# Cross-attention transformer block with layer norms, masked softmax and GELU MLP

A Trainium2 kernel in raw Bass, and a series of changes to it. Each change is traced through the code, then its result is given.

The 2048 tokens are handled as eight groups of 256, and `step(a, b, c)` pipelines three of them: a goes through the first layer norm and the k, q and v products, b through attention, and c through the second half of its projection, the MLP and the store. Each engine runs its own copy of `first_step` and `step`, and `run_steps` (on the sync queue, code of its own) emits them for groups 0 to 7, the middle ones in a `Fori` loop that takes two groups per trip. The tensor engine multiplies into PSUM banks, the scalar, vector and GPSIMD engines split operands into high and low parts and do norms, softmax and GELU, and the sync queue loads, stacks and stores. Buffers such as `x_in`, `k_stack`, `q_stack`, `xb` and `hb` have two slots, chosen by group parity. Counting semaphores order the engines; `Group.count` and `Group.loads` turn a group number into the threshold to wait for.

## The inputs

The reference program's inputs, by name, type and shape:

~~~text
x: float32 [32, 64, 256]
ctx_2048: float32 [32, 64, 256]
mask_BxS2_bf1: bool [32, 64]
L0_xattn_ln1_w: float32 [256]
L0_xattn_ln1_b: float32 [256]
L0_xattn_q_w: float32 [256, 256]
L0_xattn_q_b: float32 [256]
L0_xattn_k_w: float32 [256, 256]
L0_xattn_k_b: float32 [256]
L0_xattn_v_w: float32 [256, 256]
L0_xattn_v_b: float32 [256]
L0_xattn_cproj_w: float32 [256, 256]
L0_xattn_cproj_b: float32 [256]
L0_xattn_ln2_w: float32 [256]
L0_xattn_ln2_b: float32 [256]
L0_xattn_fc_w: float32 [256, 1024]
L0_xattn_fc_b: float32 [1024]
L0_xattn_proj_w: float32 [1024, 256]
L0_xattn_proj_b: float32 [256]
~~~

## The kernel

This version passes the check below. Parts that the changes do not touch are left out, as marked.

~~~python
from contextlib import ExitStack
import numpy as np
import concourse.bass as bass
from concourse import mybir
F32 = mybir.dt.float32
F32R = mybir.dt.float32r
BF16 = mybir.dt.bfloat16
U8 = mybir.dt.uint8
ALU = mybir.AluOpType
ACT = mybir.ActivationFunctionType
AX = mybir.AxisListType
P = 128
B, S, D, H = 32, 64, 256, 16
HD = D // H
INNER = 4 * D
N = B * S
KC = D // P
MB = INNER // P
GT = 256
TT = GT // P
G = N // GT
BG = GT // S
HP = H // 2
EPS = 1e-5
SCALE = 1.0 / float(np.sqrt(np.float32(HD)))
MASKED = -(2.0 ** 100)
PARTS = 3
Q_SLOTS = (0, 0, 0, 1, 1, 2)
K_SLOTS = (0, 1, 2, 0, 1, 0)
MASK_ROW = HD * len(Q_SLOTS)
LOADS_Q = len(Q_SLOTS)
LOADS_K = len(K_SLOTS) + 1
FC_CHUNKS = MB // 2
LOOPED = True
PAIR_OF_ONES = float(np.array([0x3F803F80], np.uint32).view(np.float32)[0])
COLS = {"ln1_w": 0, "ln1_b": 2, "q_b": 4, "k_b": 6, "v_b": 8, "ln2_w": 10, "ln2_b": 12, "fc_b": 14}
N_COLS = 14 + MB
def head_pos(h):
    return (h % 8) * 2 + h // 8
class Group:
    def __init__(self, j, c):
        self.j, self.c = j, c
        self.slot = c % 2
    def count(self, per_group, k=0):
        const = per_group * self.c + k
        if isinstance(self.j, int):
            return 2 * per_group * self.j + const
        return self.j * (2 * per_group) + const
    def loads(self, per_load, before=0):
        const = per_load * (self.c // 2 + 1 - before)
        if isinstance(self.j, int):
            return per_load * self.j + const
        return self.j * per_load + const
    def start(self):
        return self.count(GT)
def wait(eng, sem, value):
    if isinstance(value, int) and value <= 0:
        return
    eng.wait_ge(sem, value)
def build(nc, x, ctx_t, mask, cols, cproj_b, proj_b, q_w, k_w, v_w, cproj_w, fc_w, proj_w, out):
# ... lines 61 to 64 left out
    with ExitStack() as stack:
        def sb(name, shape, dt=F32):
            return stack.enter_context(nc.sbuf_tensor(name, shape, dt))
        def psum(name, shape, dt=F32):
            return stack.enter_context(nc.psum_tensor(name, shape, dt))
        def sem(name):
            return stack.enter_context(nc.semaphore(name))
# ... lines 72 to 224 left out
        def set_stack(eng, s, stacks, word):
            eng.memset(stacks[s][MASK_ROW:P, :, :].rearrange("p h t -> p (h t)").bitcast(F32), word) \
               .then_inc(stacks_set[s], 1)
        def first_full(c):
            return c.c == 0 and isinstance(c.j, int)
        def mlp_out(t, last):
            return bank7[:, 0, :, :].rearrange("p k t -> p (k t)") if t and last else bank6[:, t, :]
        def run_steps(eng, first_step, step, first=3, last=G - 2):
            first_step(Group(0, 0))
            step(Group(0, 1), Group(0, 0), None)
            for i in range(1, first):
                step(Group(0, i + 1), Group(0, i), Group(0, i - 1))
            if LOOPED:
                with eng.Fori(0, (last - first + 1) // 2) as j:
                    for c in range(2):
                        step(Group(j, c + first + 1), Group(j, c + first), Group(j, c + first - 1))
            else:
                for i in range(first, last + 1):
                    step(Group(0, i + 1), Group(0, i), Group(0, i - 1))
            for i in range(last + 1, G + 1):
                step(Group(0, i + 1) if i + 1 < G else None, Group(0, i) if i < G else None, Group(0, i - 1))
        @block.sync
        def _(sp):
# ... lines 248 to 256 left out
            def stack_mask(g):
                sp.dma_start(k_stack[g.slot][MASK_ROW:MASK_ROW + 1, :, :],
                             mask_row[0:1, bass.ds(g.start(), GT)].unsqueeze(1).broadcast_to([1, H, GT])) \
                  .then_inc(k_stacked[g.slot], 16)
            def stack_k(g):
                stack_up(g, "k", K_SLOTS, k_stack, k_stacked, (k_lead, k_second, k_third))
            def stack_q(g):
                stack_up(g, "q", Q_SLOTS, q_stack, q_stacked, (q_lead, q_second, q_third))
            def first_step(a):
                stack_k(a)
                sp.wait_ge(stacks_set[0], 1)
                sp.wait_ge(mask_ready, 1)
                stack_mask(a)
                stack_q(a)
            def step(a, b, c, ahead=True):
                if a is not None:
                    if c is None:
                        sp.wait_ge(stacks_set[1], 2)
                    wait(sp, shifted, a.count(4, -4))
                    stack_mask(a)
                    stack_k(a)
                    stack_q(a)
                    if ahead:
                        load_x(Group(a.j, a.c + 1))
                        load_ctx(Group(a.j, a.c + 1))
                if c is not None and b is not None:
                    sp.wait_ge(y_made, c.count(1, 1))
                    sp.dma_start(out_rows[:, bass.ds(c.count(TT), TT), :], y[c.slot][:]).then_inc(stored[c.slot], 16)
                if b is None:
                    for t in range(TT):
                        sp.wait_ge(y_made, c.count(1, 1 + t))
                        sp.dma_start(out_rows[:, c.count(TT, t), :], y[c.slot][:, t, :]).then_inc(stored[c.slot], 16)
            def load_x(g):
                wait(sp, z_made, g.count(1, -1))
                wait(sp, xb_made, g.count(1, -1))
                sp.dma_start(x_in[g.slot][:], x_rows[:, bass.ds(g.count(TT), TT), :]).then_inc(x_loaded[g.slot], 16)
            def load_ctx(g):
                wait(sp, ctx_split, g.count(1, -1))
                sp.dma_start(ctx_in[g.slot][:],
                             ctx_v[:, :, bass.ds(g.start(), GT)]).then_inc(ctx_loaded[g.slot], 16)
            def load_w(name, dst, w):
                sp.dma_start(dst[:], w.rearrange("(k p) n -> p k n", p=P)).then_inc(w_loaded[name], 16)
            load_ctx(Group(0, 0))
            load_w("k", w_raw["k"], k_w)
            load_x(Group(0, 0))
            load_w("v", w_raw["v"], v_w)
            sp.dma_start(col[:], cols[:, :]).then_inc(col_loaded, 16)
            load_w("q", w_raw["q"], q_w)
            sp.dma_start(mask_u8[:], mask.rearrange("(a n) -> a n", a=1)).then_inc(mask_loaded, 16)
# ... lines 306 to 327 left out
        def _(pool):
            gp = nc.gpsimd
            gp.memset(ident[:], 0.0).then_inc(idents_zeroed, 1)
            gp.memset(ident_b[:], 0.0).then_inc(idents_zeroed, 1)
            gp.memset(power[:], -0.5)
            pool.wait_ge(idents_zeroed, 2)
            for t in (ident, ident_b):
                gp.affine_select(out=t[:], in_=t[:], compare_op=ALU.not_equal, fill=1.0, base=0,
                                 pattern=[[-1, P]], channel_multiplier=1).then_inc(idents_ready, 1)
            def set_select():
                gp.memset(select[:], 0.0).then_inc(select_set, 1)
                for k in range(PARTS):
                    pool.wait_ge(select_set, 1 + k)
                    gp.affine_select(out=select[:], in_=select[:], compare_op=ALU.not_equal, fill=1.0, base=-H * k,
                                     pattern=[[-2, HP], [-1, 2], [0, S]], channel_multiplier=1) \
                      .then_inc(select_set, 1)
            def rest_of_ctx(a):
                pool.wait_ge(ctx_loaded[a.slot], a.loads(16))
                wait(pool, v_made, a.count(1))
                pool.wait_ge(ctx_high, a.count(1, 1))
                gp.tensor_tensor(ctx_lo[:], ctx_in[a.slot][:], ctx_hi[:].bitcast(F32),
                                 ALU.subtract).then_inc(ctx_split, 1)
            def scale_1(a):
                pool.wait_ge(var1_made, a.count(1, 1))
                wait(pool, z_made, a.count(1))
                gp.tensor_tensor(rs1[:], ve1[:], power[:], ALU.pow).then_inc(rs1_made, 1)
            def x_and_bias(a):
                pool.wait_ge(x_loaded[a.slot], a.loads(16))
                wait(pool, hid_made, a.count(2, -2))
                gp.tensor_tensor(xb[a.slot][:], x_in[a.slot][:],
                                 c_bias[:].unsqueeze(1).broadcast_to([P, TT, D]), ALU.add).then_inc(xb_made, 1)
            def set_stacks(s, before):
                pool.wait_ge(before, 1)
                set_stack(gp, s, k_stack, 0.0)
                set_stack(gp, s, q_stack, PAIR_OF_ONES)
                pool.wait_ge(stacks_set[s], 2)
            def first_step(a):
                set_select()
                pool.wait_ge(idents_ready, 2)
                scale_1(a)
                set_stacks(0, rs1_made)
                gp.memset(v_bd[0][:], 0.0).then_inc(v_zeroed, 1)
                third(a, "k", k_second, k_stacked, 16 * LOADS_K, k_third)
                gp.memset(v_bd[1][:], 0.0).then_inc(v_zeroed, 1)
                third(a, "q", q_second, q_stacked, 16 * LOADS_Q, q_third)
                set_stacks(1, q_third)
            def step(a, b, c):
                if a is not None:
                    rest_of_ctx(a)
                    scale_1(a)
                if c is None:
                    pool.wait_ge(bias_ready, 2)
                    x_and_bias(b)
                if c is not None:
                    if b is not None:
                        row_scale(c, 1)
                    keep_hidden(c, 0)
                    keep_hidden(c, 1)
                if a is not None:
                    third(a, "k", k_second, k_stacked, 16 * LOADS_K, k_third)
                    x_and_bias(a)
                if b is not None and c is not None:
                    rest_of_o(b, 0)
                if a is not None:
                    third(a, "q", q_second, q_stacked, 16 * LOADS_Q, q_third)
                if b is not None:
                    if c is None:
                        rest_of_o(b, 0)
                    rest_of_o(b, 1)
                    row_scale(b, 0)
                if b is not None and a is None:
                    row_scale(b, 1)
            def third(g, n, second, stacked, per_load, made):
                pool.wait_ge(second, g.count(1, 1))
                before = Group(g.j, g.c - 1)
                if not (isinstance(g.j, int) and g.c == 0):
                    wait(pool, stacked[before.slot], before.loads(per_load))
                gp.tensor_tensor(part[n, 2][:], rest[n][:], part[n, 1][:], ALU.subtract).then_inc(made, 1)
            def row_scale(g, p):
                pool.wait_ge(var2_made, g.count(2, p + 1))
                gp.tensor_tensor(rs2[:, p:p + 1], ve2[:, p:p + 1], power[:, 0:1], ALU.pow).then_inc(rs2_made, 1)
            def keep_hidden(g, p):
                pool.wait_ge(hid_made, g.count(2, p + 1))
                if p == 0:
                    wait(pool, y_made, g.count(1, -1))
                gp.tensor_tensor(hb[g.slot][:, p, :], hid[:, p, :], pb_rows[:], ALU.add).then_inc(hb_made, 1)
            def rest_of_o(g, p):
                pool.wait_ge(o_high, g.count(2, p + 1))
                wait(pool, projected, g.count(2, p))
                gp.tensor_tensor(o_lo[:], o[:], o_hi[:].bitcast(F32), ALU.subtract).then_inc(o_split, 1)
            run_steps(pool, first_step, step)
        @block.scalar
        def _(act):
            sc = nc.scalar
            def fetch_table(func):
                sc.activation(table_scratch[:], power[0:1, 0:1], func)
            def lead(g, n, made, bank, bias, stacked, per_load, first):
                act.wait_ge(made, g.count(1, 1))
                before = Group(g.j, g.c - 1)
                if not (isinstance(g.j, int) and g.c == 0):
                    wait(act, stacked[before.slot], before.loads(per_load))
                for m in range(KC):
                    last = sc.activation(part[n, 0][:, m, :], bank[:, m, :], ACT.Identity, bias=bias[:, m:m + 1])
                last.then_inc(first, 1)
            def second(g, n, left, made):
                act.wait_ge(left, g.count(1, 1))
                sc.copy(part[n, 1][:], rest[n][:]).then_inc(made, 1)
            def keep_maxima(g, p):
                act.wait_ge(n_turned, g.count(2, p + 1))
                wait(act, shifted, g.count(4, 2 * p))
                sc.copy(n_t[:], n_t_ps).then_inc(n_kept, 1)
            def exp(g, p):
                wait(act, weighed, g.count(2, p - 1))
                for s in range(2):
                    act.wait_ge(shifted, g.count(4, 2 * p + s + 1))
                    sc.activation(probs[p][:, 4 * s:4 * s + 4, :, :],
                                  scores[:, s, :].rearrange("p (h b q) -> p h b q", h=4, b=2),
                                  ACT.Exp, scale=SCALE).then_inc(exped, 1)
            def o_lead(g, p):
                act.wait_ge(o_made, g.count(2, p + 1))
                wait(act, projected, g.count(2, p))
                sc.copy(o_hi[:], o[:]).then_inc(o_high, 1)
            def chunk(g, m):
                act.wait_ge(fc_made, g.count(4, m + 1))
                for h in range(2):
                    last = sc.activation(gelu[:, 2 * m + h, :], fc_bank[m][:, h, :], ACT.Gelu_apprx_tanh,
                                         bias=fc_bias[:, 2 * m + h:2 * m + h + 1])
                last.then_inc(gelued, 1)
            def high(dst, src, count):
                sc.copy(dst[:], src[:]).then_inc(count, 1)
            def high_of_ctx(a):
                act.wait_ge(ctx_loaded[a.slot], a.loads(16))
                wait(act, v_made, a.count(1))
                high(ctx_hi, ctx_in[a.slot], ctx_high)
            def keep_even_v(a, zeroed=False):
                act.wait_ge(v_made, a.count(1, 1))
                if zeroed:
                    act.wait_ge(v_zeroed, 2)
                wait(act, weighed, a.count(2, -2))
                for par in range(2):
                    last = sc.copy(
                        v_bd[a.slot][S * par:S * par + S, :, :, par, :]
                        .rearrange("p (t b) h d -> p t b h d", b=2)[:, :, 0, :, :],
                        bank6[0:S, :, :].rearrange("p t (h w d) -> p t h w d", w=2, d=HD)[:, :, :, par, :])
                last.then_inc(v_even_kept, 1)
            def high_of_z(a):
                act.wait_ge(z_turned, a.count(1, 1))
                wait(act, q_made, a.count(1))
                high(z_hi, bank1, z_high)
            def lead_k(a):
                lead(a, "k", k_made, bank0, col[:, COLS["k_b"]:COLS["k_b"] + KC], k_stacked, 16 * LOADS_K, k_lead)
            def lead_q(a):
                lead(a, "q", q_made, bank1, q_bias, q_stacked, 16 * LOADS_Q, q_lead)
            def first_step(a):
                act.wait_ge(w_loaded["k"], 16)
                high(w_hi["k"], w_raw["k"], w_high)
                high_of_ctx(a)
                act.wait_ge(w_loaded["q"], 16)
                act.wait_ge(col_loaded, 16)
                for k in range(KC):
                    w1 = col[:, COLS["ln1_w"] + k:COLS["ln1_w"] + k + 1]
                    last = sc.activation(w_hi["q"][:, k, :], w_raw["q"][:, k, :], ACT.Copy, scale=w1)
                last.then_inc(w_high, 1)
                act.wait_ge(w_loaded["v"], 16)
                high(w_hi["v"], w_raw["v"], w_high)
                high_of_z(a)
                lead_k(a)
                second(a, "k", k_left, k_second)
                act.wait_ge(bias_ready, 1)
                lead_q(a)
                second(a, "q", q_left, q_second)
                keep_even_v(a, zeroed=True)
                act.wait_ge(w_loaded["c"], 16)
                high(w_hi["c"], w_raw["c"], w_high)
                act.wait_ge(w_loaded["fc"], 16)
                for k in range(KC):
                    w2 = col[:, COLS["ln2_w"] + k:COLS["ln2_w"] + k + 1]
                    sc.activation(fc_hi[:, k, :], fc_raw[:, k, :], ACT.Copy, scale=w2).then_inc(w_high, 1)
                act.wait_ge(idents_ready, 2)
            def step(a, b, c):
                if a is not None:
                    high_of_ctx(a)
                if b is not None:
                    fetch_table(ACT.Exp)
                if c is None:
                    act.wait_ge(w_loaded["proj"], 16)
                    high(proj_hi, proj_raw, w_high)
                    lead_k(a)
                if b is not None:
                    keep_maxima(b, 0)
                if a is not None and c is not None:
                    lead_k(a)
                if b is not None:
                    exp(b, 0)
                if a is not None:
                    high_of_z(a)
                    second(a, "k", k_left, k_second)
                if c is None:
                    lead_q(a)
                if b is not None:
                    keep_maxima(b, 1)
                if c is None:
                    second(a, "q", q_left, q_second)
                if c is not None:
                    act.wait_ge(z2_turned, c.count(1, 1))
                    wait(act, fc_made, c.count(4))
                    high(z2_hi, bank0, z2_high)
                if b is not None:
                    exp(b, 1)
                if c is not None:
                    fetch_table(ACT.Gelu_apprx_tanh)
                if a is not None:
                    keep_even_v(a, zeroed=c is None)
                if a is not None and c is not None:
                    lead_q(a)
                if c is not None:
                    if first_full(c):
                        act.wait_ge(bias_ready, 3)
                    chunk(c, 0)
                if a is not None and c is not None:
                    second(a, "q", q_left, q_second)
                if b is not None:
                    o_lead(b, 0)
                if c is not None:
                    chunk(c, 1)
                    chunk(c, 2)
                if b is not None:
                    o_lead(b, 1)
                if c is not None:
                    chunk(c, 3)
            run_steps(act, first_step, step)
        @block.vector
        def _(dve):
            ve = nc.vector
            def rest_of_w(name, count):
                dve.wait_ge(w_high, count)
                ve.tensor_tensor(w_lo[name][:], w_raw[name][:], w_hi[name][:].bitcast(F32),
                                 ALU.subtract).then_inc(w_split, 1)
            def carry_wait():
                ve.memset(wait_carrier[:], 0.0)
            def maxima(g, p):
                dve.wait_ge(scored, g.count(2, p + 1))
                ve.reduce_max(mx[:], scores[:, :, :].rearrange("p s (h k) -> p (s h) k", k=S),
                              AX.X).then_inc(maxed, 1)
                dve.wait_ge(maxed, g.count(2, p + 1))
                wait(dve, n_turned, g.count(2, p))
                ve.tensor_scalar(n_parts[:, 0, :], mx[:], -1.0, None, ALU.mult).then_inc(n_lead, 1)
                dve.wait_ge(n_lead, g.count(2, p + 1))
                ve.scalar_tensor_tensor(n_rest[:], mx[:], -1.0, n_parts[:, 0, :],
                                        ALU.mult, ALU.subtract).then_inc(n_left, 1)
                dve.wait_ge(n_left, g.count(2, p + 1))
                ve.tensor_copy(n_parts[:, 1, :], n_rest[:]).then_inc(n_second, 1)
                dve.wait_ge(n_second, g.count(2, p + 1))
                ve.tensor_tensor(n_parts[:, 2, :], n_rest[:], n_parts[:, 1, :], ALU.subtract).then_inc(n_split, 1)
            def hidden(g, p):
                bank = (bank1, bank5)[p]
                dve.wait_ge(projected, g.count(2, p + 1))
                dve.wait_ge(xb_made, g.count(1, 1))
                wait(dve, hb_made, g.count(2, p - 1))
                ve.tensor_tensor(hid[:, p, :], bank[:, 0, :], xb[g.slot][:, p, :], ALU.add).then_inc(hid_made, 1)
                dve.wait_ge(hid_made, g.count(2, p + 1))
                ve.bn_stats(st2[:, p, :], hid[:, p, :]).then_inc(st2_made, 1)
                dve.wait_ge(st2_made, g.count(2, p + 1))
                carry_wait()
                ve.bn_aggr(mv2[:, p, :], st2[:, p, :]).then_inc(mv2_made, 1)
                dve.wait_ge(mv2_made, g.count(2, p + 1))
                ve.tensor_scalar(ve2[:, p:p + 1], mv2[:, p, 1:2], EPS, None, ALU.add).then_inc(var2_made, 1)
            def normal2(g, p):
                dve.wait_ge(rs2_made, g.count(2, p + 1))
                wait(dve, z2_turned, g.count(1))
                ve.tensor_scalar(z2[:, p, :], hid[:, p, :], mv2[:, p, 0:1], rs2[:, p:p + 1],
                                 ALU.subtract, ALU.mult).then_inc(z2_made, 1)
            def left(g, n, lead, bank, bias, second, rest_made):
                dve.wait_ge(lead, g.count(1, 1))
                wait(dve, second, g.count(1))
                for m in range(KC):
                    last = ve.scalar_tensor_tensor(rest[n][:, m, :], bank[:, m, :], bias[:, m:m + 1],
                                                   part[n, 0][:, m, :], ALU.add, ALU.subtract)
                last.then_inc(rest_made, 1)
            def outputs(g, p):
                dve.wait_ge(weighed, g.count(2, p + 1))
                ve.reciprocal(recip[:], bank7[:, 1, :, :]).then_inc(recip_made, 1)
                dve.wait_ge(recip_made, g.count(2, p + 1))
                wait(dve, o_split, g.count(2, p))
                ve.tensor_tensor(o[:], bank7[:, 0, :, :], recip[:], ALU.mult).then_inc(o_made, 1)
            def parts_of(g, m):
                dve.wait_ge(gelued, g.count(4, m + 1))
                wait(dve, mlp_made, g.count(1))
                ve.tensor_copy(g_hi[:, 2 * m:2 * m + 2, :], gelu[:, 2 * m:2 * m + 2, :]).then_inc(g_high, 1)
                dve.wait_ge(g_high, g.count(4, m + 1))
                ve.tensor_tensor(g_lo[:, 2 * m:2 * m + 2, :], gelu[:, 2 * m:2 * m + 2, :],
                                 g_hi[:, 2 * m:2 * m + 2, :].bitcast(F32), ALU.subtract).then_inc(g_split, 1)
            def stats1(a):
                dve.wait_ge(x_loaded[a.slot], a.loads(16))
                for t in range(TT):
                    last = ve.bn_stats(st1[:, t, :], x_in[a.slot][:, t, :])
                last.then_inc(st1_made, 1)
            def variance1(a):
                dve.wait_ge(st1_made, a.count(1, 1))
                carry_wait()
                for t in range(TT):
                    last = ve.bn_aggr(mv1[:, t, :], st1[:, t, :])
                last.then_inc(mv1_made, 1)
                dve.wait_ge(mv1_made, a.count(1, 1))
                ve.tensor_scalar(ve1[:], mv1[:, :, 1], EPS, None, ALU.add).then_inc(var1_made, 1)
            def normal1(a):
                dve.wait_ge(rs1_made, a.count(1, 1))
                wait(dve, z_turned, a.count(1))
                for t in range(TT):
                    last = ve.tensor_scalar(z[:, t, :], x_in[a.slot][:, t, :], mv1[:, t, 0:1], rs1[:, t:t + 1],
                                            ALU.subtract, ALU.mult)
                last.then_inc(z_made, 1)
            def left_k(a):
                left(a, "k", k_lead, bank0, col[:, COLS["k_b"]:COLS["k_b"] + KC], k_third, k_left)
            def left_q(a):
                left(a, "q", q_lead, bank1, q_bias, q_third, q_left)
# ... lines 644 to 652 left out
            def rest_of_z(a):
                dve.wait_ge(z_high, a.count(1, 1))
                wait(dve, q_made, a.count(1))
                ve.tensor_tensor(z_lo[:], bank1[:], z_hi[:].bitcast(F32), ALU.subtract).then_inc(z_split, 1)
            def first_step(a):
                rest_of_w("k", 1)
                dve.wait_ge(ctx_high, 1)
                ve.tensor_tensor(ctx_lo[:], ctx_in[0][:], ctx_hi[:].bitcast(F32), ALU.subtract).then_inc(ctx_split, 1)
                stats1(a)
                variance1(a)
                dve.wait_ge(col_loaded, 16)
                ve.tensor_copy(vb_rep[:], col[:, COLS["v_b"]:COLS["v_b"] + KC].unsqueeze(2)
                               .broadcast_to([P, KC, P])).then_inc(vb_repeated, 1)
                ve.memset(ones_bd[:], 0.0).then_inc(ones_zeroed, 1)
                dve.wait_ge(ones_zeroed, 1)
                for w in range(2):
                    ve.memset(ones_bd[S * w:S * w + S, w, :], 1.0).then_inc(ones_ready, 1)
                normal1(a)
                dve.wait_ge(w_high, 2)
                for k in range(KC):
                    w1 = col[:, COLS["ln1_w"] + k:COLS["ln1_w"] + k + 1]
                    last = ve.scalar_tensor_tensor(w_lo["q"][:, k, :], w_raw["q"][:, k, :], w1,
                                                   w_hi["q"][:, k, :].bitcast(F32), ALU.mult, ALU.subtract)
                last.then_inc(w_split, 1)
                dve.wait_ge(mask_loaded, 16)
                ve.tensor_scalar(mask_row[:], mask_u8[:], 1.0, -MASKED, ALU.subtract,
                                 ALU.mult).then_inc(mask_ready, 1)
                rest_of_z(a)
                left_k(a)
                rest_of_w("v", 3)
                dve.wait_ge(bias_summed, 1)
                ve.tensor_tensor(q_bias[:], bank7[:, 0, 0, 0:KC], col[:, COLS["q_b"]:COLS["q_b"] + KC],
                                 ALU.add).then_inc(bias_ready, 1)
                left_q(a)
                dve.wait_ge(v_zeroed, 2)
                keep_odd_v(a)
                dve.wait_ge(bias_summed, 2)
                dve.wait_ge(rows_loaded, 32)
                ve.tensor_tensor(c_bias[:], bank5[:, 0, :], cb_rows[:], ALU.add).then_inc(bias_ready, 1)
                rest_of_w("c", 4)
                for k in range(KC):
                    w2 = col[:, COLS["ln2_w"] + k:COLS["ln2_w"] + k + 1]
                    dve.wait_ge(w_high, 5 + k)
                    ve.scalar_tensor_tensor(fc_lo[:, k, :], fc_raw[:, k, :], w2, fc_hi[:, k, :].bitcast(F32),
                                            ALU.mult, ALU.subtract).then_inc(w_split, 1)
            def step(a, b, c):
                if a is not None:
                    stats1(a)
                if c is None or first_full(c):
                    maxima(b, 0)
                if a is not None:
                    variance1(a)
                if c is not None and b is not None:
                    hidden(c, 1)
                if a is not None:
                    normal1(a)
                if c is not None and b is not None:
                    normal2(c, 1)
                if a is not None:
                    left_k(a)
                    rest_of_z(a)
                if b is not None:
                    maxima(b, 1)
                if c is None:
                    left_q(a)
                if b is not None:
                    outputs(b, 0)
                if c is not None:
                    dve.wait_ge(z2_high, c.count(1, 1))
                    wait(dve, fc_made, c.count(4))
                    ve.tensor_tensor(z2_lo[:], bank0[:], z2_hi[:].bitcast(F32), ALU.subtract).then_inc(z2_split, 1)
                if a is not None:
                    keep_odd_v(a)
                if c is None:
                    dve.wait_ge(w_high, 7)
                    ve.tensor_tensor(proj_lo[:], proj_raw[:], proj_hi[:].bitcast(F32),
                                     ALU.subtract).then_inc(w_split, 1)
                elif a is not None:
                    left_q(a)
                if c is not None:
                    parts_of(c, 0)
                    parts_of(c, 1)
                if b is not None:
                    outputs(b, 1)
                if c is not None:
                    parts_of(c, 2)
                    parts_of(c, 3)
                if b is not None:
                    hidden(b, 0)
                    normal2(b, 0)
                if b is not None and a is None:
                    hidden(b, 1)
                    normal2(b, 1)
                if a is not None and c is not None:
                    maxima(a, 0)
                if c is not None and b is not None:
                    dve.wait_ge(mlp_made, c.count(1, 1))
                    dve.wait_ge(hb_made, c.count(2, 2))
                    wait(dve, stored[c.slot], c.loads(16, before=1))
                    ve.tensor_tensor(y[c.slot][:], bank6[:], hb[c.slot][:], ALU.add).then_inc(y_made, 1)
                if b is None:
                    dve.wait_ge(stored[c.slot], c.loads(16, before=1))
                    for t in range(TT):
                        dve.wait_ge(mlp_made, c.count(1, 1 + t))
                        dve.wait_ge(hb_made, c.count(2, 1 + t))
                        ve.tensor_tensor(y[c.slot][:, t, :], mlp_out(t, last=True), hb[c.slot][:, t, :],
                                         ALU.add).then_inc(y_made, 1)
                if c is None:
                    dve.wait_ge(bias_summed, 3)
                    ve.tensor_tensor(fc_bias[:], bank5[:, 1, 0:MB], col[:, COLS["fc_b"]:COLS["fc_b"] + MB],
                                     ALU.add).then_inc(bias_ready, 1)
            run_steps(dve, first_step, step)
        @block.tensor
        def _(pe):
            mm = nc.tensor.matmul
            def three_pass(out_ap, a_hi, a_lo, b_hi, b_lo, first, last):
                mm(out_ap, a_hi, b_hi, start=first, stop=False, skip_group_check=True)
                mm(out_ap, a_lo, b_hi, start=False, stop=False, skip_group_check=True)
                return mm(out_ap, a_hi, b_lo, start=False, stop=last, skip_group_check=True)
            def by_feature(bank, name, r_hi, r_lo):
                for m in range(KC):
                    cols_m = slice(P * m, P * m + P)
                    for k in range(KC):
                        last = three_pass(bank[:, m, :], w_hi[name][:, k, cols_m], w_lo[name][:, k, cols_m],
                                          r_hi[:, k, :], r_lo[:, k, :], m == 0 and k == 0, k == KC - 1)
                return last
            def turn(bank, src):
                for t in range(TT):
                    for k in range(KC):
                        last = nc.tensor.transpose(bank[:, k, P * t:P * t + P], src[:, t, P * k:P * k + P], ident[:])
                return last
# ... lines 784 to 793 left out
            def turn_maxima(g, p):
                pe.wait_ge(n_split, g.count(2, p + 1))
                mm(n_t_ps, n_parts[:].rearrange("p k h -> p (k h)"), ident_b[:], start=True, stop=True,
                   skip_group_check=True).then_inc(n_turned, 1)
            def shift(g, p):
                q, k = q_stack[g.slot], k_stack[g.slot]
# ... lines 800 to 827 left out
            def project(g, p, g_next):
                pe.wait_ge(o_split, g.count(2, p + 1))
                if p == 0:
                    if g_next is not None:
                        pe.wait_ge(q_left, g_next.count(1, 1))
                    bank = bank1
                else:
                    bank = bank5
                for k in range(KC):
                    last = three_pass(bank[:, 0, :], o_hi[:, k, :], o_lo[:, k, :], w_hi["c"][:, k, :],
                                      w_lo["c"][:, k, :], k == 0, k == KC - 1)
                last.then_inc(projected, 1)
            def fc_chunk(g, m):
                bank = fc_bank[m]
                for h in range(2):
                    cols_m = slice(P * (2 * m + h), P * (2 * m + h) + P)
                    for k in range(KC):
                        last = three_pass(bank[:, h, :], fc_hi[:, k, cols_m], fc_lo[:, k, cols_m],
                                          z2_hi[:, k, :], z2_lo[:, k, :], h == 0 and k == 0, k == KC - 1)
                last.then_inc(fc_made, 1)
            def make_k(a):
                pe.wait_ge(ctx_split, a.count(1, 1))
                wait(pe, z2_split, a.count(1, -2))
                by_feature(bank0, "k", ctx_hi, ctx_lo).then_inc(k_made, 1)
# ... lines 852 to 860 left out
            def turn_z(a):
                pe.wait_ge(z_made, a.count(1, 1))
                wait(pe, hid_made, a.count(2, -3))
                turn(bank1, z).then_inc(z_turned, 1)
            def make_q(a):
                pe.wait_ge(z_split, a.count(1, 1))
                by_feature(bank1, "q", z_hi, z_lo).then_inc(q_made, 1)
            def column_sums(out_cols, w_name_raw, vec, blocks):
                for m in blocks:
                    for k in range(KC):
                        last = mm(out_cols[:, m:m + 1], w_name_raw[:, k, P * m:P * m + P],
                                  col[:, COLS[vec] + k:COLS[vec] + k + 1],
                                  start=(m == 0 and k == 0), stop=(k == KC - 1), skip_group_check=True)
                return last
            def first_step(a):
                pe.wait_ge(w_split, 1)
                make_k(a)
                pe.wait_ge(idents_ready, 2)
                turn_z(a)
                pe.wait_ge(col_loaded, 16)
                pe.wait_ge(w_loaded["q"], 16)
                column_sums(bank7[:, 0, 0, 0:KC], w_raw["q"], "ln1_b", range(KC)).then_inc(bias_summed, 1)
                pe.wait_ge(w_split, 2)
                make_q(a)
                pe.wait_ge(w_split, 3)
                make_v(a, 0)
                make_v(a, 1)
                pe.wait_ge(w_loaded["c"], 16)
                pe.wait_ge(vb_repeated, 1)
                for k in range(KC):
                    last = mm(bank5[:, 0, :], vb_rep[:, k, :], w_raw["c"][:, k, :], start=(k == 0),
                              stop=(k == KC - 1), skip_group_check=True)
                last.then_inc(bias_summed, 1)
                pe.wait_ge(w_loaded["fc"], 16)
                pe.wait_ge(bias_ready, 2)
                column_sums(bank5[:, 1, 0:MB], fc_raw, "ln2_b", range(MB // 2))
            def first_score(g):
                pe.wait_ge(k_stacked[g.slot], g.loads(16 * LOADS_K))
                pe.wait_ge(q_stacked[g.slot], g.loads(16 * LOADS_Q))
                score(g, 0)
            def mlp(g, m, t, last_group=False):
                rows = slice(P * t, P * t + P)
                for k in (2 * m, 2 * m + 1):
                    last = three_pass(mlp_out(t, last_group), g_hi[:, k, rows], g_lo[:, k, rows],
                                      proj_hi[:, k, :], proj_lo[:, k, :],
                                      k == 0 and (t == 0 or last_group), k == MB - 1)
                return last
            def step(a, b, c):
                early = c is None or first_full(c)
                if early:
                    pe.wait_ge(v_even_kept, a.count(1))
                    pe.wait_ge(v_odd_kept, a.count(1))
                if c is not None and b is not None:
                    if first_full(c):
                        pe.wait_ge(bias_ready, 3)
                    project(c, 1, a)
                if a is not None:
                    make_k(a)
                if early:
                    if c is None:
                        pe.wait_ge(stacks_set[0], 2)
                    first_score(b)
                if a is not None:
# ... lines 924 to 957 left out
                if c is not None:
                    pe.wait_ge(z2_split, c.count(1, 1))
                    if first_full(c):
                        pe.wait_ge(w_split, 7)
                    fc_chunk(c, 0)
                    pe.wait_ge(hid_made, c.count(2, 2))
                    fc_chunk(c, 1)
                if b is not None:
                    weigh(b, 1)
                if c is not None:
                    for m in (2, 3):
                        pe.wait_ge(gelued, c.count(4, m - 1))
                        fc_chunk(c, m)
                if b is not None:
                    if c is None:
                        pe.wait_ge(w_split, 4)
                    project(b, 0, a)
                if c is None:
                    column_sums(bank5[:, 1, 0:MB], fc_raw, "ln2_b", range(MB // 2, MB)).then_inc(bias_summed, 1)
                elif b is not None:
                    if a is not None:
                        pe.wait_ge(v_even_kept, a.count(1, 1))
                        pe.wait_ge(v_odd_kept, a.count(1, 1))
                    else:
                        pe.wait_ge(y_made, c.count(1))
                    for m in range(FC_CHUNKS):
                        if m == FC_CHUNKS - 1:
                            if a is not None:
                                first_score(a)
                            else:
                                pe.wait_ge(gelued, c.count(4, 4))
# ... lines 989 to 1001 left out
_INS = ("x", "ctx_t", "mask", "cols", "cproj_b", "proj_b", "q_w", "k_w", "v_w", "cproj_w", "fc_w", "proj_w")
def kernel(**inputs):
    import concourse.bacc as bacc
    from concourse.bass_utils import run_bass_kernel_spmd
    def by_partition(name):
        return np.asarray(inputs["L0_xattn_" + name]).reshape(-1, P).T
    def head_minor(w):
        halves = w.reshape(*w.shape[:-1], KC, P // HD, HD)
        return np.swapaxes(halves, -1, -2).reshape(w.shape)
# ... lines 1011 to 1023 left out
    args = [nc.dram_tensor(f"in_{n}", a.shape, mybir.dt.from_np(a.dtype), kind="ExternalInput").ap()
            for n, a in arrays.items()]
    out = nc.dram_tensor("out", (N, D), F32, kind="ExternalOutput").ap()
# ... lines 1027 to 1030 left out
~~~

## The check

Each version is built for the chip and then run in the instruction-level simulator with its race detector on. The run must end, and the outputs must be finite and agree with the reference within bounds. A version can fail by a data race (a PSUM bank conflict among them), a semaphore race, a deadlock, NaN or inf, wrong values, a read of memory that it has not written, or a refusal by the build. The simulator fills memory that was never written with NaN and refuses most reads of bytes that still belong to an earlier tile.

## Change 1, to the kernel above

~~~diff
--- before.py
+++ after.py
@@ -31,7 +31,7 @@
 LOADS_Q = len(Q_SLOTS)
 LOADS_K = len(K_SLOTS) + 1
 FC_CHUNKS = MB // 2
-LOOPED = True
+LOOPED = False
 PAIR_OF_ONES = float(np.array([0x3F803F80], np.uint32).view(np.float32)[0])
 COLS = {"ln1_w": 0, "ln1_b": 2, "q_b": 4, "k_b": 6, "v_b": 8, "ln2_w": 10, "ln2_b": 12, "fc_b": 14}
 N_COLS = 14 + MB
@@ -509,25 +509,17 @@
                     high_of_ctx(a)
                 if b is not None:
                     fetch_table(ACT.Exp)
-                if c is None:
-                    act.wait_ge(w_loaded["proj"], 16)
-                    high(proj_hi, proj_raw, w_high)
+                if a is not None:
                     lead_k(a)
                 if b is not None:
                     keep_maxima(b, 0)
-                if a is not None and c is not None:
-                    lead_k(a)
                 if b is not None:
                     exp(b, 0)
                 if a is not None:
                     high_of_z(a)
                     second(a, "k", k_left, k_second)
-                if c is None:
-                    lead_q(a)
                 if b is not None:
                     keep_maxima(b, 1)
-                if c is None:
-                    second(a, "q", q_left, q_second)
                 if c is not None:
                     act.wait_ge(z2_turned, c.count(1, 1))
                     wait(act, fc_made, c.count(4))
~~~

The change unrolls the main loop and, in the scalar engine's `step`, puts `lead_k(a)` ahead of `keep_maxima(b, 0)` for every group and deletes the copy into `proj_hi` and the `lead_q` and `second` calls made when `c is None`. Two things are to be checked: whether `w_high` reaches 7 with `proj_hi` written before its readers, and whether `q_lead` and `q_second` are raised once for every group, `Group(0, 1)` included.

`w_high` is raised for `w_hi["k"]`, `w_hi["q"]`, `w_hi["v"]`, `w_hi["c"]` and twice for `fc_hi`: six times. The seventh was `high(proj_hi, proj_raw, w_high)`. `dve.wait_ge(w_high, 7)` stays in the `c is None` step and nothing writes `proj_hi`, so this is a fault. The vector engine comes to it only after `outputs(b, 0)` and `keep_odd_v(a)`.

`q_lead` is 1 after `first_step`. In the step with a = `Group(0, 1)`, b = `Group(0, 0)` and c = `None`, the `lead_q(a)` that is left stands under `if a is not None and c is not None:` and is skipped. The vector engine there runs `left_q(a)` before `outputs(b, 0)`, and `left` waits for `q_lead` at `g.count(1, 1)`, which is 2. So `o_made` stays 0.

The scalar engine gets past `keep_maxima(b, 1)` and `exp(b, 1)`, since `maxima(b, 1)` precedes `left_q(a)`. At `o_lead(b, 0)` it waits for `o_made` 1. Its next `lead_q` lies in the following step, behind that wait. Vector waits for `q_lead`, scalar for `o_made`, and neither moves.

Verdict: it deadlocks.

Result: the version deadlocked.

~~~text
DeadlockException: Deadlock detected!
simulate(): machine quiescent with 41 timeline(s) still parked — deadlock:
  Core 0: ACT waits for DVE, DVE waits for ACT.
  Core 0: ACT is stuck at I-616 (TensorCopy, kernel.py:449): o_made (Sem174) is 0 and must be >= 1. DVE I-1143 (TensorTensor,
~~~

## Change 2, to the kernel above

~~~diff
--- before.py
+++ after.py
@@ -31,7 +31,7 @@
 LOADS_Q = len(Q_SLOTS)
 LOADS_K = len(K_SLOTS) + 1
 FC_CHUNKS = MB // 2
-LOOPED = True
+LOOPED = False
 PAIR_OF_ONES = float(np.array([0x3F803F80], np.uint32).view(np.float32)[0])
 COLS = {"ln1_w": 0, "ln1_b": 2, "q_b": 4, "k_b": 6, "v_b": 8, "ln2_w": 10, "ln2_b": 12, "fc_b": 14}
 N_COLS = 14 + MB
@@ -357,7 +357,7 @@
                 gp.tensor_tensor(xb[a.slot][:], x_in[a.slot][:],
                                  c_bias[:].unsqueeze(1).broadcast_to([P, TT, D]), ALU.add).then_inc(xb_made, 1)
             def set_stacks(s, before):
-                pool.wait_ge(before, 1)
+                pool.wait_ge(before, 1 + s)
                 set_stack(gp, s, k_stack, 0.0)
                 set_stack(gp, s, q_stack, PAIR_OF_ONES)
                 pool.wait_ge(stacks_set[s], 2)
@@ -370,12 +370,12 @@
                 third(a, "k", k_second, k_stacked, 16 * LOADS_K, k_third)
                 gp.memset(v_bd[1][:], 0.0).then_inc(v_zeroed, 1)
                 third(a, "q", q_second, q_stacked, 16 * LOADS_Q, q_third)
-                set_stacks(1, q_third)
             def step(a, b, c):
                 if a is not None:
                     rest_of_ctx(a)
                     scale_1(a)
                 if c is None:
+                    set_stacks(1, rs1_made)
                     pool.wait_ge(bias_ready, 2)
                     x_and_bias(b)
                 if c is not None:
@@ -689,19 +689,22 @@
                 dve.wait_ge(bias_summed, 2)
                 dve.wait_ge(rows_loaded, 32)
                 ve.tensor_tensor(c_bias[:], bank5[:, 0, :], cb_rows[:], ALU.add).then_inc(bias_ready, 1)
-                rest_of_w("c", 4)
-                for k in range(KC):
-                    w2 = col[:, COLS["ln2_w"] + k:COLS["ln2_w"] + k + 1]
-                    dve.wait_ge(w_high, 5 + k)
-                    ve.scalar_tensor_tensor(fc_lo[:, k, :], fc_raw[:, k, :], w2, fc_hi[:, k, :].bitcast(F32),
-                                            ALU.mult, ALU.subtract).then_inc(w_split, 1)
             def step(a, b, c):
                 if a is not None:
                     stats1(a)
-                if c is None or first_full(c):
+                if a is not None:
+                    variance1(a)
+                if c is None:
+                    rest_of_w("c", 4)
+                    for k in range(KC):
+                        w2 = col[:, COLS["ln2_w"] + k:COLS["ln2_w"] + k + 1]
+                        dve.wait_ge(w_high, 5 + k)
+                        ve.scalar_tensor_tensor(fc_lo[:, k, :], fc_raw[:, k, :], w2, fc_hi[:, k, :].bitcast(F32),
+                                                ALU.mult, ALU.subtract).then_inc(w_split, 1)
+                    dve.wait_ge(bias_summed, 3)
+                    ve.tensor_tensor(fc_bias[:], bank5[:, 1, 0:MB], col[:, COLS["fc_b"]:COLS["fc_b"] + MB],
+                                     ALU.add).then_inc(bias_ready, 1)
                     maxima(b, 0)
-                if a is not None:
-                    variance1(a)
                 if c is not None and b is not None:
                     hidden(c, 1)
                 if a is not None:
@@ -743,7 +746,7 @@
                 if b is not None and a is None:
                     hidden(b, 1)
                     normal2(b, 1)
-                if a is not None and c is not None:
+                if a is not None:
                     maxima(a, 0)
                 if c is not None and b is not None:
                     dve.wait_ge(mlp_made, c.count(1, 1))
@@ -757,10 +760,6 @@
                         dve.wait_ge(hb_made, c.count(2, 1 + t))
                         ve.tensor_tensor(y[c.slot][:, t, :], mlp_out(t, last=True), hb[c.slot][:, t, :],
                                          ALU.add).then_inc(y_made, 1)
-                if c is None:
-                    dve.wait_ge(bias_summed, 3)
-                    ve.tensor_tensor(fc_bias[:], bank5[:, 1, 0:MB], col[:, COLS["fc_b"]:COLS["fc_b"] + MB],
-                                     ALU.add).then_inc(bias_ready, 1)
             run_steps(dve, first_step, step)
         @block.tensor
         def _(pe):
@@ -893,7 +892,7 @@
                 last.then_inc(bias_summed, 1)
                 pe.wait_ge(w_loaded["fc"], 16)
                 pe.wait_ge(bias_ready, 2)
-                column_sums(bank5[:, 1, 0:MB], fc_raw, "ln2_b", range(MB // 2))
+                column_sums(bank5[:, 1, 0:MB], fc_raw, "ln2_b", range(MB)).then_inc(bias_summed, 1)
             def first_score(g):
                 pe.wait_ge(k_stacked[g.slot], g.loads(16 * LOADS_K))
                 pe.wait_ge(q_stacked[g.slot], g.loads(16 * LOADS_Q))
@@ -906,7 +905,7 @@
                                       k == 0 and (t == 0 or last_group), k == MB - 1)
                 return last
             def step(a, b, c):
-                early = c is None or first_full(c)
+                early = c is None
                 if early:
                     pe.wait_ge(v_even_kept, a.count(1))
                     pe.wait_ge(v_odd_kept, a.count(1))
@@ -973,7 +972,7 @@
                         pe.wait_ge(w_split, 4)
                     project(b, 0, a)
                 if c is None:
-                    column_sums(bank5[:, 1, 0:MB], fc_raw, "ln2_b", range(MB // 2, MB)).then_inc(bias_summed, 1)
+                    first_score(a)
                 elif b is not None:
                     if a is not None:
                         pe.wait_ge(v_even_kept, a.count(1, 1))
~~~

The change unrolls the loop, moves all the `fc_bias` column sums into `first_step`, `set_stacks(1, ...)` and the `w_lo["c"]` and `fc_lo` work into the `c is None` step and the `fc_bias` add to an earlier place in it, and issues `first_score` and `maxima` of `Group(0, 1)` there. Two things are to be checked: whether the moved waits on `w_high`, `bias_summed` and `rs1_made` form no cycle, and whether `Group(0, 1)`'s values leave `bank6` before `make_v` overwrites it with `early` narrowed.

`scale_1(a)` raises `rs1_made` to 2 right before `set_stacks(1, rs1_made)`, whose wait is now `1 + s` = 2. The Trainium skill's GPSIMD page says consecutive Pool instructions are no barrier between the Q7 cores; this wait puts the memsets behind the last one. `scale_1(a)` needs `var1_made` 2, and `variance1(a)` precedes every moved vector wait. Those ask for `w_high` 4, 5 and 6, raised by the scalar engine's `first_step`, and `bias_summed` 3, raised by the tensor engine's `first_step` behind `bias_ready` 2 from the vector engine's `first_step`. All sources lie a step earlier, so no circle forms.

The step for `Group(0, 2)` now opens with `project(c, 1, a)`, c being `Group(0, 0)`, which waits for `o_split` 2. That follows `o_high` 2 from `o_lead(b, 1)`, which follows `o_made` 2 from `outputs(b, 1)`. One step earlier `keep_even_v(a)` stands before `o_lead(b, 1)` on the scalar queue and `keep_odd_v(a)` before `outputs(b, 1)` on the vector queue. Both queues are strict FIFO (PSUM page), so `Group(0, 1)`'s values leave `bank6` before any later `make_v`.

Verdict: it passes the check.

Result: the version passed the check.

## Change 3, on top of change 2

~~~diff
--- before.py
+++ after.py
@@ -497,12 +497,6 @@
                 lead_q(a)
                 second(a, "q", q_left, q_second)
                 keep_even_v(a, zeroed=True)
-                act.wait_ge(w_loaded["c"], 16)
-                high(w_hi["c"], w_raw["c"], w_high)
-                act.wait_ge(w_loaded["fc"], 16)
-                for k in range(KC):
-                    w2 = col[:, COLS["ln2_w"] + k:COLS["ln2_w"] + k + 1]
-                    sc.activation(fc_hi[:, k, :], fc_raw[:, k, :], ACT.Copy, scale=w2).then_inc(w_high, 1)
                 act.wait_ge(idents_ready, 2)
             def step(a, b, c):
                 if a is not None:
@@ -510,9 +504,15 @@
                 if b is not None:
                     fetch_table(ACT.Exp)
                 if c is None:
+                    act.wait_ge(w_loaded["c"], 16)
+                    high(w_hi["c"], w_raw["c"], w_high)
+                    act.wait_ge(w_loaded["fc"], 16)
+                    for k in range(KC):
+                        w2 = col[:, COLS["ln2_w"] + k:COLS["ln2_w"] + k + 1]
+                        sc.activation(fc_hi[:, k, :], fc_raw[:, k, :], ACT.Copy, scale=w2).then_inc(w_high, 1)
+                    lead_k(a)
                     act.wait_ge(w_loaded["proj"], 16)
                     high(proj_hi, proj_raw, w_high)
-                    lead_k(a)
                 if b is not None:
                     keep_maxima(b, 0)
                 if a is not None and c is not None:
~~~

The change moves the scalar engine's writes of `w_hi["c"]` and `fc_hi` from `first_step` into the `c is None` step, and puts `lead_k(a)` ahead of the `proj_hi` copy. Two things are to be checked: whether `w_high` increments come in the order that the vector engine's counts 4 to 7 assume, and whether `high_of_ctx(a)` and `lead_k(a)` wait on nothing that itself waits for the moved writes.

In `first_step` the scalar engine raises `w_high` to 3, for k, q and v. In the `c is None` step it raises 4 with `w_hi["c"]`, 5 and 6 with the KC = 2 parts of `fc_hi`, then runs `lead_k(a)`, which raises only `k_lead`, and raises 7 with `proj_hi`. The vector engine asks for 4 in `rest_of_w("c", 4)`, for `5 + k` = 5 and 6, and for 7 before `proj_lo`. Every count still names the buffer its reader wants. The tensor engine reads `w_hi["c"]` after `w_split` 4 and `fc_hi` after `w_split` 7, both raised behind these waits.

The moved writes wait only for the loads of c and fc. Ahead of them `high_of_ctx(a)` waits for `ctx_loaded[1]` and `v_made` 1, which the tensor engine's `first_step` raises behind `w_split` 3, hence behind `w_high` 3. `lead_k(a)` follows the writes. It waits for `k_stacked[0]` at 16 * 7 = 112, all loads of `Group(0, 0)`, and for `k_made` 2. `make_k(a)` needs `ctx_split` 2, which Pool raises once `high_of_ctx(a)` has set `ctx_high` to 2. Neither needs the moved writes.

Verdict: it passes the check.

Result: the version passed the check.

## Change 4, to the kernel above

~~~diff
--- before.py
+++ after.py
@@ -375,28 +375,23 @@
                 if a is not None:
                     rest_of_ctx(a)
                     scale_1(a)
-                if c is None:
-                    pool.wait_ge(bias_ready, 2)
-                    x_and_bias(b)
-                if c is not None:
-                    if b is not None:
-                        row_scale(c, 1)
-                    keep_hidden(c, 0)
+                if c is not None and b is not None:
+                    row_scale(c, 1)
                     keep_hidden(c, 1)
                 if a is not None:
                     third(a, "k", k_second, k_stacked, 16 * LOADS_K, k_third)
                     x_and_bias(a)
-                if b is not None and c is not None:
+                if b is not None:
                     rest_of_o(b, 0)
                 if a is not None:
                     third(a, "q", q_second, q_stacked, 16 * LOADS_Q, q_third)
                 if b is not None:
-                    if c is None:
-                        rest_of_o(b, 0)
                     rest_of_o(b, 1)
                     row_scale(b, 0)
+                    keep_hidden(b, 0)
                 if b is not None and a is None:
                     row_scale(b, 1)
+                    keep_hidden(b, 1)
             def third(g, n, second, stacked, per_load, made):
                 pool.wait_ge(second, g.count(1, 1))
                 before = Group(g.j, g.c - 1)
~~~

The change rearranges the GPSIMD `step`: `x_and_bias(b)` and its `bias_ready` wait go, `rest_of_o(b, 0)` takes one place, and each `keep_hidden` follows its `row_scale`. Two things are to be checked: whether `keep_hidden(b, 0)` can wait on `y_made` there without a cycle through `hb_made`, and whether `xb[0]` and `xb_made` hold `Group(0, 0)`'s sum when `hidden` reads it.

`keep_hidden(g, 0)` waits for `y_made` at `g.count(1, -1)`, which is n - 1 for group n. In the step where b is group n, the vector engine has raised that count at the end of the step before, for group n - 2, the last user of `hb[g.slot]`. Its add for group n - 1 needs `hb_made` 2n, and `keep_hidden(c, 1)` supplies the last of these earlier in the same Pool step. For group 0 the value is -1 and `wait` drops it. No circle forms here.

`xb[0]` got `Group(0, 0)`'s sum from `x_and_bias(b)`, now deleted. In the `c is None` step `x_and_bias(a)` writes `xb[1]` for `Group(0, 1)` and raises `xb_made` to 1. `hidden(b, 0)` for `Group(0, 0)` waits for `xb_made` at `g.count(1, 1)` = 1, passes on that increment, and reads `xb[0]`. The first write to `xb[0]` is `x_and_bias` of `Group(0, 2)`, which waits for `hid_made` 2, so it comes after both reads. `hidden` therefore reads unwritten memory. `xb_made` also ends at 7 where `Group(0, 7)` wants 8, but that wait is met much later.

Verdict: it reads memory that it has not written, or goes out of bounds.

Result: the version read memory that it had not written, or went out of bounds.

~~~text
RuntimeError: Attempt to read data for sbuf tensor xb0 (id: 67) accessed memory that's uninitialized
~~~
